# Moving the `weigh_own` product from ScalarE to GpSimd and re-ordering the slot schedule on ScalarE, VectorE and TensorE

A Trainium2 kernel in raw Bass, reviewed for correctness before it was run.

## The reference

~~~python
import numpy as np
import jax
import jax.numpy as jnp
def _softmax(x, axis=-1):
    return jax.nn.softmax(x, axis=axis)
def _gelu(x):
    return jax.nn.gelu(x, approximate=True)
def _silu(x):
    return jax.nn.silu(x)
def _sigmoid(x):
    return jax.nn.sigmoid(x)
def _layernorm(x, axis=-1, eps=1e-5):
    m = jnp.mean(x, axis=axis, keepdims=True)
    v = jnp.var(x, axis=axis, keepdims=True)
    return (x - m) / jnp.sqrt(v + eps)
def _scatter_add(tgt, idx, src, axis=0):
    return tgt.at[idx].add(src)
def _segment_sum(src, seg, n):
    return jax.ops.segment_sum(src, seg, n)
kernel_name = 'mk_conv_seq_d1_conv_nchw256_f40d03'
def setup_inputs(seed: int = 0):
    np.random.seed(seed)
    _w = jnp.asarray
    def _rec_inputs():
        import jax
        import jax.numpy as jnp
        _gk = jax.random.key(seed)
        x = 7.22e-05 + 1 * jax.random.normal(jax.random.fold_in(_gk, 1), (16, 256, 64, 32), jnp.float32)
        return x
    x = _rec_inputs()
    def _L0_conv_setup():
        import jax, jax.numpy as jnp
        import numpy as np
        B, C, H, W = (16, 256, 64, 32)
        HID = C // 8
        NEG = -9000000000000000.0
        def _spatial_adj(h, w):
            ii, jj = np.meshgrid(np.arange(h), np.arange(w), indexing='ij')
            pi, pj = (ii.reshape(-1), jj.reshape(-1))
            di = np.abs(pi[:, None] - pi[None, :])
            dj = np.abs(pj[:, None] - pj[None, :])
            return (di <= 1) & (dj <= 1) & ~((di == 0) & (dj == 0))
        def _channel_adj(c):
            i = np.arange(c)
            return np.abs(i[:, None] - i[None, :]) == 1
        def _bn_relu(y, g, b, m, v):
            inv = g / jnp.sqrt(v + 1e-05)
            return jax.nn.relu(y * inv[:, None, None] + (b - m * inv)[:, None, None])
        key = jax.random.key(seed)
        ks = jax.random.split(key, 12)
        return {'x': jax.random.normal(ks[0], (B, C, H, W), dtype=jnp.float32), 'wa': jax.random.normal(ks[1], (HID, C), dtype=jnp.float32) * 0.05, 'ga': jax.random.uniform(ks[2], (HID,), dtype=jnp.float32) + 0.5, 'ba': jax.random.normal(ks[3], (HID,), dtype=jnp.float32) * 0.1, 'ma': jnp.zeros((HID,), dtype=jnp.float32), 'va': jnp.ones((HID,), dtype=jnp.float32), 'ws': jax.random.normal(ks[4], (HID, C), dtype=jnp.float32) * 0.05, 'gs': jax.random.uniform(ks[5], (HID,), dtype=jnp.float32) + 0.5, 'bs': jax.random.normal(ks[6], (HID,), dtype=jnp.float32) * 0.1, 'ms': jnp.zeros((HID,), dtype=jnp.float32), 'vs': jnp.ones((HID,), dtype=jnp.float32), 'gama': jax.random.uniform(ks[7], (1,), dtype=jnp.float32)}
    _L0_conv_all = _L0_conv_setup()
    _L0_conv_in = {k: v for k, v in _L0_conv_all.items() if k in ('wa', 'ga', 'ba', 'ma', 'va', 'ws', 'gs', 'bs', 'ms', 'vs', 'gama', )}
    del _L0_conv_all
    return {
        "x": x,
        "L0_conv_wa": _L0_conv_in["wa"],
        "L0_conv_ga": _L0_conv_in["ga"],
        "L0_conv_ba": _L0_conv_in["ba"],
        "L0_conv_ma": _L0_conv_in["ma"],
        "L0_conv_va": _L0_conv_in["va"],
        "L0_conv_ws": _L0_conv_in["ws"],
        "L0_conv_gs": _L0_conv_in["gs"],
        "L0_conv_bs": _L0_conv_in["bs"],
        "L0_conv_ms": _L0_conv_in["ms"],
        "L0_conv_vs": _L0_conv_in["vs"],
        "L0_conv_gama": _L0_conv_in["gama"],
    }
def reference(x, L0_conv_wa, L0_conv_ga, L0_conv_ba, L0_conv_ma, L0_conv_va, L0_conv_ws, L0_conv_gs, L0_conv_bs, L0_conv_ms, L0_conv_vs, L0_conv_gama):
    import jax
    import jax.numpy as jnp
    def _L0_conv_ref(x, wa, ga, ba, ma, va, ws, gs, bs, ms, vs, gama):
        import jax, jax.numpy as jnp
        import numpy as np
        B, C, H, W = (16, 256, 64, 32)
        HID = C // 8
        NEG = -9000000000000000.0
        def _spatial_adj(h, w):
            ii, jj = np.meshgrid(np.arange(h), np.arange(w), indexing='ij')
            pi, pj = (ii.reshape(-1), jj.reshape(-1))
            di = np.abs(pi[:, None] - pi[None, :])
            dj = np.abs(pj[:, None] - pj[None, :])
            return (di <= 1) & (dj <= 1) & ~((di == 0) & (dj == 0))
        def _channel_adj(c):
            i = np.arange(c)
            return np.abs(i[:, None] - i[None, :]) == 1
        def _bn_relu(y, g, b, m, v):
            inv = g / jnp.sqrt(v + 1e-05)
            return jax.nn.relu(y * inv[:, None, None] + (b - m * inv)[:, None, None])
        b, c, h, w = x.shape
        n = h * w
        adj = jnp.asarray(_spatial_adj(h, w))
        cadj = jnp.asarray(_channel_adj(c))
        alpha = _bn_relu(jnp.einsum('bchw,oc->bohw', x, wa), ga, ba, ma, va)
        sigma = _bn_relu(jnp.einsum('bchw,oc->bohw', x, ws), gs, bs, ms, vs)
        xf = x.reshape(b, c, n)
        af = alpha.reshape(b, -1, n)
        sf = sigma.reshape(b, -1, n)
        att = jnp.einsum('bkn,bkm->bnm', af, sf)
        att = jax.nn.softmax(jnp.where(adj, att, NEG), axis=2)
        h_s = jnp.einsum('bnm,bcm->bcn', att, xf).reshape(b, c, h, w)
        Gc = jnp.einsum('bcn,bdn->bcd', xf, xf)
        catt = jax.nn.softmax(jnp.where(cadj, Gc, NEG), axis=2)
        h_p = jnp.einsum('bcd,bdn->bcn', catt, xf).reshape(b, c, h, w)
        h_prime = jax.nn.elu(h_s + h_p)
        return (1.0 - gama) * x + gama * h_prime
    def _gn(v, G=32, eps=1e-5):
        B_, C_, H_, W_ = v.shape
        g = v.reshape(B_, G, C_ // G, H_, W_)
        m = jnp.mean(g, axis=(2, 3, 4), keepdims=True)
        s = jnp.var(g, axis=(2, 3, 4), keepdims=True)
        return ((g - m) / jnp.sqrt(s + eps)).reshape(v.shape)
    def _ln_c(v, eps=1e-6):
        m = jnp.mean(v, axis=1, keepdims=True)
        s = jnp.var(v, axis=1, keepdims=True)
        return (v - m) / jnp.sqrt(s + eps)
    def _ln_t(v, eps=1e-5):
        m = jnp.mean(v, axis=-1, keepdims=True)
        s = jnp.var(v, axis=-1, keepdims=True)
        return (v - m) / jnp.sqrt(s + eps)
    def _to_tokens(v):
        B_, C_, H_, W_ = v.shape
        return v.reshape(B_, C_, H_ * W_).transpose(0, 2, 1)
    def _from_tokens(t, like):
        B_, C_, H_, W_ = like.shape
        return t.transpose(0, 2, 1).reshape(B_, C_, H_, W_)
    x = _L0_conv_ref(x, L0_conv_wa, L0_conv_ga, L0_conv_ba, L0_conv_ma, L0_conv_va, L0_conv_ws, L0_conv_gs, L0_conv_bs, L0_conv_ms, L0_conv_vs, L0_conv_gama)
    return x
_drawn_inputs = setup_inputs
def setup_inputs(seed=0):
    import zlib
    import numpy as np
    out = dict(_drawn_inputs(seed))
    spreads = {'L0_conv_ma': (0.0, 0.1),
     'L0_conv_va': (1.0, 0.6),
     'L0_conv_ms': (0.0, 0.3),
     'L0_conv_vs': (1.0, 0.594)}
    factors = {}
    for name, (base, spread) in spreads.items():
        noise = np.random.default_rng([zlib.crc32(name.encode()), seed]).standard_normal(out[name].shape)
        drawn = base * np.exp(spread * noise) if base else spread * noise
        out[name] = jnp.asarray(drawn.astype(out[name].dtype))
    for name, factor in factors.items():
        out[name] = (out[name] * factor).astype(out[name].dtype)
    return out
~~~

## The kernel before

This version passed the check below.

~~~python
from contextlib import ExitStack
import concourse.bass as bass
from concourse import mybir
B, C, H, W = 16, 256, 64, 32
HID = C // 8
P = 128
HALF = C // P
N = H * W
QUARTERS = P // HID
QR = H // QUARTERS
QN = QR * W
WIN = 4 * W
KEYS = WIN // 2
GROUPS = N // WIN
GQ = GROUPS // QUARTERS
STEPS = B * QUARTERS
XBUFS = 3
BLENDS = 4
NEG = -9000000000000000.0
BAND = HID + 1
SHIFT = 64
EDGE, HALO = 128, 384
SPREAD = 112
NEARS = 4 * 16
C_ID, C_DOWN = 0, P
C_BAND = 2 * P
C_END = C_BAND + 3 * BAND
C_MASK = C_END + 4
MASKS = 6 * WIN
C_ALL = C_MASK + MASKS
V_GAMA, V_ONE, V_MINUS = 8, 9, 10
def graph_attention(nc, x, w_t, vectors, constants, out):
    fp32, bf16 = mybir.dt.float32, mybir.dt.bfloat16
    ALU = mybir.AluOpType
    ACT = mybir.ActivationFunctionType
    AX = mybir.AxisListType
    x_img = x.rearrange("b (p h) r w -> b p h (r w)", h=HALF)
    out_img = out.rearrange("b (p h) r w -> b p h (r w)", h=HALF)
    ctx = ExitStack()
    with ctx:
        def sb(name, shape, dt=fp32):
            return ctx.enter_context(nc.sbuf_tensor(name, shape, dt))
        def bank(name):
            return ctx.enter_context(nc.psum_tensor(name, [P, 512], fp32))
        def sem(name):
            return ctx.enter_context(nc.semaphore(name))
        xs = [sb(f"x{j}", [P, HALF, N + 2 * W]) for j in range(XBUFS)]
        near = [sb(f"near{j}", [P, HALF, N]) for j in range(2)]
        upper = [sb(f"upper{j}", [P, GROUPS + 1, C]) for j in range(2)]
        const = sb("const", [P, C_ALL])
        ident_b = sb("ident_b", [P, P], bf16)
        mask_b = sb("mask_b", [P, MASKS], bf16)
        wt = sb("wt", [P, HALF, 2 * HID])
        vec = sb("vec", [P, 11])
        bn = sb("bn", [P, 8, 2])
        mix = sb("mix", [P, 2])
        query = [sb(f"query{j}", [P, QN]) for j in range(2)]
        key = [sb(f"key{j}", [P, QN + 2 * W]) for j in range(2)]
        neg_max = [sb(f"neg_max{i}", [P, GQ]) for i in range(2)]
        row_sum = [sb(f"row_sum{i}", [P, GQ]) for i in range(2)]
        row_inv = [sb(f"row_inv{i}", [P, GQ]) for i in range(2)]
        probs = [sb(f"probs{i}", [P, GQ, WIN]) for i in range(2)]
        probs_t = [sb(f"probs_t{i}", [P, GQ * P]) for i in range(2)]
        band = sb("band", [P, 3, BAND])
        gram = sb("gram", [P, 3])
        gram_e = sb("gram_e", [P, 2, 2])
        pair_max = sb("pair_max", [P, 2])
        gram_d = sb("gram_d", [P, 2, 2])
        gram_x = sb("gram_x", [P, 2, 2])
        pair_sum = sb("pair_sum", [P, 2])
        pair_inv = sb("pair_inv", [P, 2])
        catt = sb("catt", [P, 2, 2])
        elu = [sb(f"elu{i}", [P, HALF, QN]) for i in range(2)]
        blend = [sb(f"blend{i}", [P, HALF, QN]) for i in range(BLENDS)]
        xp = bank("xp")
        score = bank("score")
        et = bank("et")
        gb = bank("gb")
        z = [[bank(f"z{i}{h}") for h in range(HALF)] for i in range(2)]
        const_in = sem("const_in")
        ident_in = sem("ident_in")
        x_in = [[sem(f"x_in{j}{q}") for q in range(QUARTERS)] for j in range(XBUFS)]
        near_in = [[sem(f"near_in{j}{q}") for q in range(QUARTERS)] for j in range(2)]
        stored = [sem(f"stored{i}") for i in range(BLENDS)]
        pads_done = sem("pads_done")
        near_zero = sem("near_zero")
        casts_done = sem("casts_done")
        bn_step = sem("bn_step")
        bn_var = sem("bn_var")
        bn_root = sem("bn_root")
        bn_done = sem("bn_done")
        z_open = sem("z_open")
        xt_done = sem("xt_done")
        xt_out = sem("xt_out")
        query_done = sem("query_done")
        query_out = sem("query_out")
        key_done = sem("key_done")
        key_out = sem("key_out")
        halo_done = sem("halo_done")
        halo_out = sem("halo_out")
        score_done = sem("score_done")
        max_done = sem("max_done")
        exp_done = sem("exp_done")
        inv_done = sem("inv_done")
        norm_done = sem("norm_done")
        pt_done = sem("pt_done")
        pt_out = sem("pt_out")
        gram_done = sem("gram_done")
        gram_step = sem("gram_step")
        gram_side = sem("gram_side")
        shift_done = sem("shift_done")
        gram_ready = sem("gram_ready")
        gram_exp = sem("gram_exp")
        catt_done = sem("catt_done")
        product_done = sem("product_done")
        mix_done = sem("mix_done")
        z_half = sem("z_half")
        z_done = sem("z_done")
        ez_done = sem("ez_done")
        elu_done = sem("elu_done")
        gama_done = sem("gama_done")
        keep_done = sem("keep_done")
        blend_done = sem("blend_done")
        block = ctx.enter_context(nc.Block())
        ident = const[:, C_ID:C_ID + P]
        slots = range(-QUARTERS, STEPS + 3)
        def real(s):
            return 0 <= s < STEPS
        def cols(q):
            return slice(W + q * QN, W + (q + 1) * QN)
        @block.sync
        def _(sp):
            def load_x(b, q):
                if b >= XBUFS:
                    s = (b - XBUFS) * QUARTERS + q
                    sp.wait_ge(halo_done, b - XBUFS + 1)
                    sp.wait_ge(product_done, 2 * s + 2)
                    sp.wait_ge(keep_done, s + 1)
                    sp.wait_ge(near_in[(b - XBUFS) % 2][q], NEARS * ((b - XBUFS) // 2 + 1))
                sp.dma_start(xs[b % XBUFS][:, :, cols(q)], x_img[b][:, :, q * QN:(q + 1) * QN])\
                    .then_inc(x_in[b % XBUFS][q], 16)
            def build_near(b, q):
                sp.wait_ge(x_in[b % XBUFS][q], 16 * (b // XBUFS + 1))
                if b >= 2:
                    sp.wait_ge(mix_done, 2 * ((b - 2) * QUARTERS + q) + 2)
                j, signal = b % 2, near_in[b % 2][q]
                xb = xs[b % XBUFS]
                for lo, hi in ((0, SPREAD), (SPREAD, P - 1)):
                    sp.dma_start(near[j][lo + 1:hi + 1, 0, q * QN:(q + 1) * QN], xb[lo:hi, 1, cols(q)]).then_inc(signal, 16)
                    sp.dma_start(near[j][lo:hi, 1, q * QN:(q + 1) * QN], xb[lo + 1:hi + 1, 0, cols(q)]).then_inc(signal, 16)
            def store(s):
                sp.wait_ge(blend_done, s + 1)
                q = s % QUARTERS
                sp.dma_start(out_img[s // QUARTERS, :, :, q * QN:(q + 1) * QN], blend[s % BLENDS][:, :, :])\
                    .then_inc(stored[s % BLENDS], 16)
            sp.dma_start(const[:, 0:C_BAND], constants[:, 0:C_BAND]).then_inc(ident_in, 16)
            load_x(0, 0)
            sp.dma_start(vec[:, :], vectors).then_inc(const_in, 16)
            sp.dma_start(wt[:, :, :], w_t).then_inc(const_in, 16)
            for q in range(1, QUARTERS):
                load_x(0, q)
            sp.dma_start(const[:, C_BAND:], constants[:, C_BAND:]).then_inc(const_in, 16)
            sp.wait_ge(near_zero, 2)
            for t in slots:
                b, q = t // QUARTERS, t % QUARTERS
                if b + 2 < B:
                    load_x(b + 2, q)
                if b + 1 < B:
                    build_near(b + 1, q)
                if real(t - 3):
                    store(t - 3)
            for i in range(BLENDS):
                sp.wait_ge(stored[i], 16 * (STEPS // BLENDS))
        @block.gpsimd
        def _(pool):
            def keep_x(s):
                b, q = s // QUARTERS, s % QUARTERS
                if s == 0:
                    pool.wait_ge(bn_var, 1)
                pool.wait_ge(x_in[b % XBUFS][q], 16 * (b // XBUFS + 1))
                if s >= BLENDS:
                    pool.wait_ge(stored[s % BLENDS], 16 * (s // BLENDS))
                nc.gpsimd.tensor_scalar(blend[s % BLENDS][:, :, :], xs[b % XBUFS][:, :, cols(q)], mix[:, 0:1], mix[:, 1:2],
                                        ALU.mult, ALU.add).then_inc(keep_done, 1)
            def add_elu(s):
                pool.wait_ge(keep_done, s + 1)
                pool.wait_ge(gama_done, s + 1)
                nc.gpsimd.tensor_tensor(blend[s % BLENDS][:, :, :], elu[s % 2][:, :, :], blend[s % BLENDS][:, :, :],
                                        ALU.add).then_inc(blend_done, 1)
            for j in range(XBUFS):
                nc.gpsimd.memset(xs[j][:, :, 0:W], 0.0).then_inc(pads_done, 1)
                nc.gpsimd.memset(xs[j][:, :, W + N:], 0.0).then_inc(pads_done, 1)
            for j in range(2):
                nc.gpsimd.memset(near[j][:, :, :], 0.0).then_inc(near_zero, 1)
            for t in slots:
                if real(t - 1):
                    keep_x(t - 1)
                if real(t - 3):
                    add_elu(t - 3)
        @block.scalar
        def _(act):
            def move_xt(b, q, i):
                g = GQ * q + 2 * i
                act.wait_ge(xt_done, 2 * QUARTERS * b + 2 * q + i + 1)
                if b >= 2:
                    act.wait_ge(z_done, (b - 2) * QUARTERS + q + 1)
                nc.scalar.activation(upper[b % 2][:, g:g + 2, :], xp[:, :].rearrange("p (v c) -> p v c", v=2),
                                     ACT.Copy).then_inc(xt_out, 1)
            def move_query(b):
                act.wait_ge(query_done, b + 1)
                nc.scalar.activation(query[b % 2][:, :], gb[:, :], ACT.Relu, bias=bn[:, 7, 0:1], scale=bn[:, 6, 0:1])\
                    .then_inc(query_out, 1)
            def move_key(b):
                act.wait_ge(key_done, b + 1)
                nc.scalar.activation(key[b % 2][:, W:W + QN], gb[:, :], ACT.Relu, bias=bn[:, 7, 1:2],
                                     scale=bn[:, 6, 1:2]).then_inc(key_out, 1)
            def move_halo(b):
                act.wait_ge(halo_done, b + 1)
                nc.scalar.activation(key[b % 2][:, :].rearrange("p (r w) -> p r w", w=W)[:, 0:QR + 2:QR + 1, :],
                                     gb[:, HALO:HALO + 2 * W].rearrange("p (r w) -> p r w", w=W), ACT.Relu,
                                     bias=bn[:, 7, 1:2], scale=bn[:, 6, 1:2]).then_inc(halo_out, 1)
                if b >= 2:
                    act.wait_ge(z_done, (b - 1) * QUARTERS)
                nc.scalar.activation(upper[b % 2][0:KEYS, GROUPS, :], gb[0:KEYS, EDGE:EDGE + C], ACT.Copy)\
                    .then_inc(halo_out, 1)
            def exp_scores(s):
                act.wait_ge(max_done, s + 1)
                if s >= 2:
                    act.wait_ge(pt_done, s - 1)
                for v in range(GQ):
                    last = nc.scalar.activation(probs[s % 2][:, v, :], score[:, v * WIN:(v + 1) * WIN], ACT.Exp,
                                                bias=neg_max[s % 2][:, v:v + 1], accum_out=row_sum[s % 2][:, v:v + 1])
                last.then_inc(exp_done, 1)
            def exp_gram(b):
                act.wait_ge(gram_ready, b + 1)
                nc.scalar.activation(gram_x[:, :, :], gram_d[:, :, :], ACT.Exp).then_inc(gram_exp, 1)
            def weigh_own(s, h):
                b, q = s // QUARTERS, s % QUARTERS
                act.wait_ge(catt_done, b + 1)
                if s < 2:
                    act.wait_ge(z_open, 1)
                if s >= 2:
                    act.wait_ge(elu_done, 2 * (s - 2) + h + 1)
                nc.scalar.activation(z[s % 2][h][:, :], xs[b % XBUFS][:, 1 - h, cols(q)], ACT.Identity,
                                     scale=catt[:, h, 1 - h:2 - h], bias=vec[:, V_ONE:V_ONE + 1]).then_inc(product_done, 1)
            def exp_z(s, h):
                act.wait_ge(z_done, s + 1)
                if s >= 2:
                    act.wait_ge(blend_done, s - 1)
                nc.scalar.activation(elu[s % 2][:, h, :], z[s % 2][h][:, :], ACT.Exp, bias=vec[:, V_MINUS:V_MINUS + 1])\
                    .then_inc(ez_done, 1)
            def times_gama(s):
                act.wait_ge(elu_done, 2 * s + 2)
                nc.scalar.activation(elu[s % 2][:, :, :], elu[s % 2][:, :, :], ACT.Identity,
                                     scale=vec[:, V_GAMA:V_GAMA + 1]).then_inc(gama_done, 1)
            act.wait_ge(bn_var, 1)
            nc.scalar.activation(bn[:, 1, :], bn[:, 0, :], ACT.Sqrt).then_inc(bn_root, 1)
            act.wait_ge(bn_done, 1)
            for t in slots:
                b, q = t // QUARTERS, t % QUARTERS
                if b + 1 < B:
                    move_xt(b + 1, q, 0)
                for h in range(HALF):
                    if real(t - 3):
                        exp_z(t - 3, h)
                if real(t):
                    exp_scores(t)
                if b + 1 < B:
                    move_xt(b + 1, q, 1)
                if q == 1 and 0 <= b < B:
                    exp_gram(b)
                if q == 2 and b + 1 < B:
                    move_query(b + 1)
                if q == 3 and b + 1 < B:
                    move_key(b + 1)
                for h in range(HALF):
                    if real(t - 1):
                        weigh_own(t - 1, h)
                if real(t - 3):
                    times_gama(t - 3)
                if q == 3 and b + 1 < B:
                    move_halo(b + 1)
        @block.vector
        def _(dve):
            steps = [0]
            def chain(ins):
                steps[0] += 1
                ins.then_inc(bn_step, 1)
                dve.wait_ge(bn_step, steps[0])
            gram_steps = [0]
            def then(ins):
                gram_steps[0] += 1
                ins.then_inc(gram_step, 1)
                dve.wait_ge(gram_step, gram_steps[0])
            def maxima(s):
                dve.wait_ge(score_done, s + 1)
                nc.vector.reduce_max(neg_max[s % 2][:, :], score[:, :].rearrange("p (v m) -> p v m", m=WIN), AX.X,
                                     negate=True).then_inc(max_done, 1)
            def normalise(s):
                dve.wait_ge(exp_done, s + 1)
                nc.vector.reciprocal(row_inv[s % 2][:, :], row_sum[s % 2][:, :]).then_inc(inv_done, 1)
                dve.wait_ge(inv_done, s + 1)
                nc.vector.tensor_tensor(probs[s % 2][:, :, :], probs[s % 2][:, :, :],
                                        row_inv[s % 2][:, :].unsqueeze(2).to_broadcast([P, GQ, WIN]),
                                        ALU.mult).then_inc(norm_done, 1)
            def move_probs(s):
                dve.wait_ge(pt_done, s + 1)
                if s >= 2:
                    dve.wait_ge(z_done, s - 1)
                nc.vector.tensor_copy(probs_t[s % 2][:, :], et[:, :]).then_inc(pt_out, 1)
            def mix_channels(s, h):
                b, q = s // QUARTERS, s % QUARTERS
                dve.wait_ge(near_in[b % 2][q], NEARS * (b // 2 + 1))
                dve.wait_ge(product_done, 2 * s + h + 1)
                zh = z[s % 2][h]
                nc.vector.scalar_tensor_tensor(zh[:, :], near[b % 2][:, h, q * QN:(q + 1) * QN], catt[:, h, h:h + 1],
                                               zh[:, :], ALU.mult, ALU.add).then_inc(mix_done, 1)
            def elu_out(s, h):
                dve.wait_ge(ez_done, 2 * s + h + 1)
                nc.vector.scalar_tensor_tensor(elu[s % 2][:, h, :], elu[s % 2][:, h, :], 1.0, z[s % 2][h][:, :],
                                               ALU.min, ALU.max).then_inc(elu_done, 1)
            def gram_pick(b):
                dve.wait_ge(gram_done, b + 1)
                then(nc.vector.tensor_tensor(band[:, :, :], const[:, C_BAND:C_BAND + 3 * BAND]
                                             .rearrange("p (l k) -> p l k", l=3),
                                             gb[:, 0:BAND].unsqueeze(1).to_broadcast([P, 3, BAND]),
                                             ALU.mult))
                nc.vector.reduce_sum(gram[:, :], band[:, :, :], AX.X).then_inc(gram_side, 1)
            def gram_softmax_in(b):
                dve.wait_ge(gram_side, b + 1)
                flat = gram_e[:, :, :].rearrange("p s l -> p (s l)")
                nc.vector.tensor_tensor(flat[:, 0:3], gram[:, :], const[:, C_END:C_END + 3], ALU.add)
                dve.wait_ge(shift_done, b + 1)
                then(nc.vector.tensor_tensor(flat[:, 3:4], gb[:, SHIFT:SHIFT + 1], const[:, C_END + 3:C_END + 4],
                                             ALU.add))
                then(nc.vector.reduce_max(pair_max[:, :], gram_e[:, :, :], AX.X))
                nc.vector.tensor_tensor(gram_d[:, :, :], gram_e[:, :, :],
                                        pair_max[:, :].unsqueeze(2).to_broadcast([P, 2, 2]),
                                        ALU.subtract).then_inc(gram_ready, 1)
            def gram_softmax_out(b):
                dve.wait_ge(gram_exp, b + 1)
                then(nc.vector.reduce_sum(pair_sum[:, :], gram_x[:, :, :], AX.X))
                then(nc.vector.reciprocal(pair_inv[:, :], pair_sum[:, :]))
                nc.vector.tensor_tensor(catt[:, :, :], gram_x[:, :, :],
                                        pair_inv[:, :].unsqueeze(2).to_broadcast([P, 2, 2]),
                                        ALU.mult).then_inc(catt_done, 1)
            dve.wait_ge(ident_in, 16)
            nc.vector.tensor_copy(ident_b[:, :], ident).then_inc(casts_done, 1)
            dve.wait_ge(const_in, 48)
            nc.vector.tensor_copy(mask_b[:, :], const[:, C_MASK:C_MASK + MASKS]).then_inc(casts_done, 1)
            part = vec[:, 0:8].rearrange("p (s n) -> p n s", s=2)
            chain(nc.vector.tensor_scalar(bn[:, 0, :], part[:, 3, :], 1e-5, None, ALU.add))
            nc.vector.tensor_scalar(mix[:, 0:1], vec[:, 8:9], -1.0, 1.0, ALU.mult, ALU.add)
            nc.vector.tensor_scalar(mix[:, 1:2], vec[:, 8:9], -1.0, None, ALU.mult).then_inc(bn_var, 1)
            dve.wait_ge(bn_root, 1)
            chain(nc.vector.reciprocal(bn[:, 2, :], bn[:, 1, :]))
            chain(nc.vector.tensor_tensor(bn[:, 3, :], bn[:, 0, :], bn[:, 2, :], ALU.mult))
            chain(nc.vector.tensor_tensor(bn[:, 4, :], bn[:, 1, :], bn[:, 3, :], ALU.add))
            chain(nc.vector.tensor_scalar(bn[:, 3, :], bn[:, 4, :], 0.5, None, ALU.mult))
            chain(nc.vector.reciprocal(bn[:, 5, :], bn[:, 3, :]))
            chain(nc.vector.tensor_tensor(bn[:, 6, :], part[:, 0, :], bn[:, 5, :], ALU.mult))
            chain(nc.vector.tensor_tensor(bn[:, 2, :], part[:, 2, :], bn[:, 6, :], ALU.mult))
            nc.vector.tensor_tensor(bn[:, 7, :], part[:, 1, :], bn[:, 2, :], ALU.subtract).then_inc(bn_done, 1)
            for t in slots:
                b, q = t // QUARTERS, t % QUARTERS
                if q == 1 and 0 <= b < B:
                    gram_softmax_in(b)
                if real(t):
                    maxima(t)
                for h in range(HALF):
                    if real(t - 3):
                        elu_out(t - 3, h)
                if q == 1 and 0 <= b < B:
                    gram_softmax_out(b)
                if real(t):
                    normalise(t)
                if q == 0 and 0 <= b < B:
                    gram_pick(b)
                if real(t - 1):
                    move_probs(t - 1)
                for h in range(HALF):
                    if real(t - 1):
                        mix_channels(t - 1, h)
        @block.tensor
        def _(pe):
            def mm(o, l, r, start, stop, **kw):
                return nc.tensor.matmul(o, l, r, start=start, stop=stop, skip_group_check=True, **kw)
            def transpose_x(b, q, i):
                xb = xs[b % XBUFS]
                pe.wait_ge(x_in[b % XBUFS][q], 16 * (b // XBUFS + 1))
                if b + q + i > 0:
                    pe.wait_ge(xt_out, 2 * QUARTERS * b + 2 * q + i)
                for v in range(2):
                    at0 = (GQ * q + 2 * i + v) * WIN
                    for h in range(HALF):
                        last = nc.tensor.transpose(xp[:, v * C + h * P:v * C + (h + 1) * P], xb[:, h, at0:at0 + WIN], ident)
                last.then_inc(xt_done, 1)
            def project(b, weights, signal):
                xb = xs[b % XBUFS]
                for h in range(HALF):
                    for q in range(QUARTERS):
                        last = mm(gb[q * HID:(q + 1) * HID, :], wt[:, h, weights], xb[:, h, cols(q)],
                                  h == 0, h == HALF - 1, tile_position=(0, q * HID))
                last.then_inc(signal, 1)
            def project_query(b):
                pe.wait_ge(x_in[b % XBUFS][QUARTERS - 1], 16 * (b // XBUFS + 1))
                if b > 0:
                    pe.wait_ge(gram_ready, b)
                project(b, slice(0, HID), query_done)
            def project_key(b):
                pe.wait_ge(query_out, b + 1)
                project(b, slice(HID, 2 * HID), key_done)
            def edges(b):
                xb = xs[b % XBUFS]
                pe.wait_ge(key_out, b + 1)
                for h in range(HALF):
                    nc.tensor.transpose(gb[0:KEYS, EDGE + h * P:EDGE + (h + 1) * P],
                                        xb[:, h, GROUPS * WIN:GROUPS * WIN + KEYS], ident)
                for h in range(HALF):
                    rows = xb[:, h, :].rearrange("p (r w) -> p r w", w=W)
                    for q in range(QUARTERS):
                        last = mm(gb[q * HID:(q + 1) * HID, HALO:HALO + 2 * W], wt[:, h, HID:],
                                  rows[:, q * QR:q * QR + QR + 2:QR + 1, :],
                                  h == 0, h == HALF - 1, tile_position=(0, q * HID))
                last.then_inc(halo_done, 1)
            def gram_band(b):
                pe.wait_ge(xt_out, 2 * QUARTERS * (b + 1))
                pe.wait_ge(halo_out, 2 * (b + 1))
                for g in range(GROUPS + 1):
                    k = P if g < GROUPS else KEYS
                    for blk in range(P // HID):
                        mine, other = blk * HID, P + blk * HID - 1
                        last = mm(gb[mine:mine + HID, 0:BAND], upper[b % 2][0:k, g, mine:mine + HID],
                                  upper[b % 2][0:k, g, other:other + BAND], g == 0, g == GROUPS, tile_position=(0, mine))
                last.then_inc(gram_done, 1)
            def shift_gram(b):
                pe.wait_ge(gram_side, b + 1)
                mm(gb[:, SHIFT:SHIFT + 1], const[:, C_DOWN:C_DOWN + P], gram[:, 0:1], True, True)\
                    .then_inc(shift_done, 1)
            def scores(s):
                b, q = s // QUARTERS, s % QUARTERS
                pe.wait_ge(halo_out, 2 * (b + 1))
                if s > 0:
                    pe.wait_ge(exp_done, s)
                m0 = (q > 0) * WIN + (q == QUARTERS - 1) * WIN
                mm(score[:, :], ident_b[:, :], mask_b[:, m0:m0 + GQ * WIN], True, False)
                rows = slice(q * HID, (q + 1) * HID)
                for v in range(GQ):
                    k0 = v * WIN
                    own = query[b % 2][rows, k0:k0 + KEYS]
                    low = query[b % 2][rows, k0 + KEYS:k0 + WIN]
                    mm(score[0:64, k0:k0 + WIN], own, key[b % 2][rows, k0:k0 + WIN],
                       False, True, tile_position=(q * HID, 0))
                    mm(score[64:P, k0:k0 + KEYS], low, key[b % 2][rows, k0 + WIN:k0 + WIN + KEYS],
                       False, True, tile_position=(q * HID, 64))
                    last = mm(score[64:P, k0 + KEYS:k0 + WIN], low, key[b % 2][rows, k0 + KEYS:k0 + WIN],
                              False, True, tile_position=(q * HID, 64))
                last.then_inc(score_done, 1)
            def transpose_probs(s):
                pe.wait_ge(norm_done, s + 1)
                if s > 0:
                    pe.wait_ge(pt_out, s)
                for v in range(GQ):
                    last = nc.tensor.transpose(et[:, v * P:(v + 1) * P], probs[s % 2][:, v, :], ident)
                last.then_inc(pt_done, 1)
            def z_sums(s, phase):
                b, q = s // QUARTERS, s % QUARTERS
                if phase == 0:
                    pe.wait_ge(pt_out, s + 1)
                    pe.wait_ge(mix_done, 2 * s + 2)
                else:
                    pe.wait_ge(z_half, s + 1)
                up, pt = upper[b % 2], probs_t[s % 2]
                def add(row, h, g, lo, hi):
                    return mm(z[s % 2][h][:, lo:hi], up[row:row + KEYS, GQ * q + g, h * P:(h + 1) * P],
                              pt[row:row + KEYS, lo:hi], False, True, tile_position=(row, 0))
                even, odd = phase, 1 - phase
                add(0, even, 0, 0, KEYS)
                for g in range(GQ):
                    add(64, odd, g, g * WIN, (g + 1) * WIN)
                    last = add(0, even, g + 1, g * WIN + KEYS, min((g + 1) * WIN + KEYS, QN))
                last.then_inc(z_done if phase else z_half, 1)
            pe.wait_ge(ident_in, 16)
            pe.wait_ge(pads_done, 2 * XBUFS)
            for t in slots:
                b, q = t // QUARTERS, t % QUARTERS
                if b + 1 < B:
                    transpose_x(b + 1, q, 0)
                if t == 0:
                    pe.wait_ge(casts_done, 2)
                    for i in range(2):
                        for h in range(HALF):
                            last = mm(z[i][h][:, :], ident_b[:, :], mask_b[:, 0:QN], True, True)
                    last.then_inc(z_open, 1)
                if q == 0 and real(t - 2):
                    z_sums(t - 2, 0)
                if real(t):
                    scores(t)
                if q == 0 and 0 <= b < B:
                    gram_band(b)
                if q > 0 and real(t - 2):
                    z_sums(t - 2, 0)
                if b + 1 < B:
                    transpose_x(b + 1, q, 1)
                if real(t - 1):
                    transpose_probs(t - 1)
                if q == 2 and b + 1 < B:
                    if b < 0:
                        pe.wait_ge(const_in, 48)
                    project_query(b + 1)
                if q == 3 and b + 1 < B:
                    project_key(b + 1)
                if real(t - 2):
                    z_sums(t - 2, 1)
                if q == 0 and 0 <= b < B:
                    shift_gram(b)
                if q == 3 and b + 1 < B:
                    edges(b + 1)
def shape_constants():
    import numpy as np
    const = np.zeros((P, C_ALL), np.float32)
    i = np.arange(P)
    const[i, C_ID + i] = 1.0
    const[i[1:], C_DOWN + i[:-1]] = 1.0
    const[i, C_BAND + i % HID] = 1.0
    const[0, C_BAND] = 0.0
    for n in range(1, 3):
        const[i, C_BAND + n * BAND + i % HID + 1] = 1.0
    const[0, C_END] = NEG
    const[P - 1, C_END + 3] = NEG
    kind, query_row, query_col = i // KEYS, (i // W) % 2 + 1, i % W
    key_row, key_col = np.arange(WIN) // W, np.arange(WIN) % W
    key_row = (key_row + 2 * kind[:, None]) % 4
    di = abs(query_row[:, None] - key_row)
    dj = abs(query_col[:, None] - key_col)
    near = (di <= 1) & (dj <= 1) & ~((di == 0) & (dj == 0))
    for n in range(6):
        inside = np.ones((P, WIN), bool)
        if n == 0:
            inside &= ~((kind[:, None] == 0) & (key_row == 0))
        if n == 5:
            inside &= ~((kind[:, None] == 1) & (key_row == 3))
        const[:, C_MASK + n * WIN:C_MASK + (n + 1) * WIN] = np.where(near & inside, 0.0, NEG)
    return const
def kernel(**inputs):
    import numpy as np
    import concourse.bacc as bacc
    from concourse.bass_utils import run_bass_kernel_spmd
    a = {name.replace("L0_conv_", ""): np.asarray(v) for name, v in inputs.items()}
    w_t = np.concatenate([a["wa"], a["ws"]], axis=0).T.reshape(P, HALF, 2 * HID)
    norms = np.stack([a[n + s] for s in "as" for n in "gbmv"], axis=1)
    vectors = np.concatenate([np.tile(norms, (QUARTERS, 1)), np.tile(a["gama"].reshape(1, 1), (P, 1)),
                              np.tile(np.array([[1.0, -1.0]], np.float32), (P, 1))], axis=1)
    arrays = {"x_dram": a["x"], "w_dram": w_t, "vectors_dram": vectors, "constants_dram": shape_constants()}
    arrays = {name: np.ascontiguousarray(v) for name, v in arrays.items()}
    nc = bacc.Bacc("TRN2", target_bir_lowering=False, num_devices=1)
    args = [nc.dram_tensor(name, v.shape, mybir.dt.from_np(v.dtype), kind="ExternalInput").ap()
            for name, v in arrays.items()]
    out = nc.dram_tensor("out_dram", (B, C, H, W), mybir.dt.float32, kind="ExternalOutput").ap()
    graph_attention(nc, *args, out)
    result = run_bass_kernel_spmd(nc, [arrays], core_ids=[0])
    return result.results[0]["out_dram"]
~~~

## The change

The change takes load off ScalarE. The product of `xs[:, 1 - h]`, the adjacent channel in the same partition, with its attention weight, plus one, is now a GpSimd `tensor_scalar` into a double-buffered SBUF tile `product`. VectorE then adds the `near` term and writes `z` in PSUM once. The pipeline is re-ordered so that `elu` work comes first in a slot and the projections of the next image start one slot earlier on TensorE, with `edges` moved ahead of `z_sums(t - 2, 1)` in its slot. The constant columns for 1 and -1 in `vec` give way to immediates.

~~~diff
--- before.py
+++ after.py
@@ -27,9 +27,9 @@
 C_END = C_BAND + 3 * BAND
 C_MASK = C_END + 4
 MASKS = 6 * WIN
 C_ALL = C_MASK + MASKS
-V_GAMA, V_ONE, V_MINUS = 8, 9, 10
+V_GAMA = 8
 def graph_attention(nc, x, w_t, vectors, constants, out):
     fp32, bf16 = mybir.dt.float32, mybir.dt.bfloat16
     ALU = mybir.AluOpType
     ACT = mybir.ActivationFunctionType
@@ -50,9 +50,9 @@
         const = sb("const", [P, C_ALL])
         ident_b = sb("ident_b", [P, P], bf16)
         mask_b = sb("mask_b", [P, MASKS], bf16)
         wt = sb("wt", [P, HALF, 2 * HID])
-        vec = sb("vec", [P, 11])
+        vec = sb("vec", [P, 9])
         bn = sb("bn", [P, 8, 2])
         mix = sb("mix", [P, 2])
         query = [sb(f"query{j}", [P, QN]) for j in range(2)]
         key = [sb(f"key{j}", [P, QN + 2 * W]) for j in range(2)]
@@ -69,8 +69,9 @@
         gram_x = sb("gram_x", [P, 2, 2])
         pair_sum = sb("pair_sum", [P, 2])
         pair_inv = sb("pair_inv", [P, 2])
         catt = sb("catt", [P, 2, 2])
+        product = [sb(f"product{i}", [P, HALF, QN]) for i in range(2)]
         elu = [sb(f"elu{i}", [P, HALF, QN]) for i in range(2)]
         blend = [sb(f"blend{i}", [P, HALF, QN]) for i in range(BLENDS)]
         xp = bank("xp")
         score = bank("score")
@@ -181,8 +182,16 @@
                 if s >= BLENDS:
                     pool.wait_ge(stored[s % BLENDS], 16 * (s // BLENDS))
                 nc.gpsimd.tensor_scalar(blend[s % BLENDS][:, :, :], xs[b % XBUFS][:, :, cols(q)], mix[:, 0:1], mix[:, 1:2],
                                         ALU.mult, ALU.add).then_inc(keep_done, 1)
+            def weigh_own(s):
+                b, q = s // QUARTERS, s % QUARTERS
+                pool.wait_ge(catt_done, b + 1)
+                if s >= 2:
+                    pool.wait_ge(mix_done, 2 * (s - 2) + 2)
+                for h in range(HALF):
+                    nc.gpsimd.tensor_scalar(product[s % 2][:, h, :], xs[b % XBUFS][:, 1 - h, cols(q)],
+                                            catt[:, h, 1 - h:2 - h], 1.0, ALU.mult, ALU.add).then_inc(product_done, 1)
             def add_elu(s):
                 pool.wait_ge(keep_done, s + 1)
                 pool.wait_ge(gama_done, s + 1)
                 nc.gpsimd.tensor_tensor(blend[s % BLENDS][:, :, :], elu[s % 2][:, :, :], blend[s % BLENDS][:, :, :],
@@ -194,8 +203,9 @@
                 nc.gpsimd.memset(near[j][:, :, :], 0.0).then_inc(near_zero, 1)
             for t in slots:
                 if real(t - 1):
                     keep_x(t - 1)
+                    weigh_own(t - 1)
                 if real(t - 3):
                     add_elu(t - 3)
         @block.scalar
         def _(act):
@@ -233,22 +243,13 @@
                 last.then_inc(exp_done, 1)
             def exp_gram(b):
                 act.wait_ge(gram_ready, b + 1)
                 nc.scalar.activation(gram_x[:, :, :], gram_d[:, :, :], ACT.Exp).then_inc(gram_exp, 1)
-            def weigh_own(s, h):
-                b, q = s // QUARTERS, s % QUARTERS
-                act.wait_ge(catt_done, b + 1)
-                if s < 2:
-                    act.wait_ge(z_open, 1)
-                if s >= 2:
-                    act.wait_ge(elu_done, 2 * (s - 2) + h + 1)
-                nc.scalar.activation(z[s % 2][h][:, :], xs[b % XBUFS][:, 1 - h, cols(q)], ACT.Identity,
-                                     scale=catt[:, h, 1 - h:2 - h], bias=vec[:, V_ONE:V_ONE + 1]).then_inc(product_done, 1)
             def exp_z(s, h):
                 act.wait_ge(z_done, s + 1)
                 if s >= 2:
                     act.wait_ge(blend_done, s - 1)
-                nc.scalar.activation(elu[s % 2][:, h, :], z[s % 2][h][:, :], ACT.Exp, bias=vec[:, V_MINUS:V_MINUS + 1])\
+                nc.scalar.activation(elu[s % 2][:, h, :], z[s % 2][h][:, :], ACT.Exp, bias=-1.0)\
                     .then_inc(ez_done, 1)
             def times_gama(s):
                 act.wait_ge(elu_done, 2 * s + 2)
                 nc.scalar.activation(elu[s % 2][:, :, :], elu[s % 2][:, :, :], ACT.Identity,
@@ -257,28 +258,25 @@
             nc.scalar.activation(bn[:, 1, :], bn[:, 0, :], ACT.Sqrt).then_inc(bn_root, 1)
             act.wait_ge(bn_done, 1)
             for t in slots:
                 b, q = t // QUARTERS, t % QUARTERS
+                for h in range(HALF):
+                    if real(t - 3):
+                        exp_z(t - 3, h)
                 if b + 1 < B:
                     move_xt(b + 1, q, 0)
-                for h in range(HALF):
-                    if real(t - 3):
-                        exp_z(t - 3, h)
+                if q == 2 and b + 1 < B:
+                    move_query(b + 1)
+                if q == 3 and b + 1 < B:
+                    move_key(b + 1)
+                if real(t - 3):
+                    times_gama(t - 3)
+                if q == 1 and 0 <= b < B:
+                    exp_gram(b)
                 if real(t):
                     exp_scores(t)
                 if b + 1 < B:
                     move_xt(b + 1, q, 1)
-                if q == 1 and 0 <= b < B:
-                    exp_gram(b)
-                if q == 2 and b + 1 < B:
-                    move_query(b + 1)
-                if q == 3 and b + 1 < B:
-                    move_key(b + 1)
-                for h in range(HALF):
-                    if real(t - 1):
-                        weigh_own(t - 1, h)
-                if real(t - 3):
-                    times_gama(t - 3)
                 if q == 3 and b + 1 < B:
                     move_halo(b + 1)
         @block.vector
         def _(dve):
@@ -311,11 +309,13 @@
             def mix_channels(s, h):
                 b, q = s // QUARTERS, s % QUARTERS
                 dve.wait_ge(near_in[b % 2][q], NEARS * (b // 2 + 1))
                 dve.wait_ge(product_done, 2 * s + h + 1)
-                zh = z[s % 2][h]
-                nc.vector.scalar_tensor_tensor(zh[:, :], near[b % 2][:, h, q * QN:(q + 1) * QN], catt[:, h, h:h + 1],
-                                               zh[:, :], ALU.mult, ALU.add).then_inc(mix_done, 1)
+                if s < 2:
+                    dve.wait_ge(z_open, 1)
+                nc.vector.scalar_tensor_tensor(z[s % 2][h][:, :], near[b % 2][:, h, q * QN:(q + 1) * QN],
+                                               catt[:, h, h:h + 1], product[s % 2][:, h, :],
+                                               ALU.mult, ALU.add).then_inc(mix_done, 1)
             def elu_out(s, h):
                 dve.wait_ge(ez_done, 2 * s + h + 1)
                 nc.vector.scalar_tensor_tensor(elu[s % 2][:, h, :], elu[s % 2][:, h, :], 1.0, z[s % 2][h][:, :],
                                                ALU.min, ALU.max).then_inc(elu_done, 1)
@@ -362,23 +362,23 @@
             chain(nc.vector.tensor_tensor(bn[:, 2, :], part[:, 2, :], bn[:, 6, :], ALU.mult))
             nc.vector.tensor_tensor(bn[:, 7, :], part[:, 1, :], bn[:, 2, :], ALU.subtract).then_inc(bn_done, 1)
             for t in slots:
                 b, q = t // QUARTERS, t % QUARTERS
+                for h in range(HALF):
+                    if real(t - 3):
+                        elu_out(t - 3, h)
                 if q == 1 and 0 <= b < B:
                     gram_softmax_in(b)
                 if real(t):
                     maxima(t)
-                for h in range(HALF):
-                    if real(t - 3):
-                        elu_out(t - 3, h)
+                if real(t - 1):
+                    move_probs(t - 1)
                 if q == 1 and 0 <= b < B:
                     gram_softmax_out(b)
+                if q == 0 and 0 <= b < B:
+                    gram_pick(b)
                 if real(t):
                     normalise(t)
-                if q == 0 and 0 <= b < B:
-                    gram_pick(b)
-                if real(t - 1):
-                    move_probs(t - 1)
                 for h in range(HALF):
                     if real(t - 1):
                         mix_channels(t - 1, h)
         @block.tensor
@@ -503,20 +503,20 @@
                 if b + 1 < B:
                     transpose_x(b + 1, q, 1)
                 if real(t - 1):
                     transpose_probs(t - 1)
-                if q == 2 and b + 1 < B:
+                if q == 1 and b + 1 < B:
                     if b < 0:
                         pe.wait_ge(const_in, 48)
                     project_query(b + 1)
+                if q == 2 and b + 1 < B:
+                    project_key(b + 1)
                 if q == 3 and b + 1 < B:
-                    project_key(b + 1)
+                    edges(b + 1)
                 if real(t - 2):
                     z_sums(t - 2, 1)
                 if q == 0 and 0 <= b < B:
                     shift_gram(b)
-                if q == 3 and b + 1 < B:
-                    edges(b + 1)
 def shape_constants():
     import numpy as np
     const = np.zeros((P, C_ALL), np.float32)
     i = np.arange(P)
@@ -548,10 +548,9 @@
     from concourse.bass_utils import run_bass_kernel_spmd
     a = {name.replace("L0_conv_", ""): np.asarray(v) for name, v in inputs.items()}
     w_t = np.concatenate([a["wa"], a["ws"]], axis=0).T.reshape(P, HALF, 2 * HID)
     norms = np.stack([a[n + s] for s in "as" for n in "gbmv"], axis=1)
-    vectors = np.concatenate([np.tile(norms, (QUARTERS, 1)), np.tile(a["gama"].reshape(1, 1), (P, 1)),
-                              np.tile(np.array([[1.0, -1.0]], np.float32), (P, 1))], axis=1)
+    vectors = np.concatenate([np.tile(norms, (QUARTERS, 1)), np.tile(a["gama"].reshape(1, 1), (P, 1))], axis=1)
     arrays = {"x_dram": a["x"], "w_dram": w_t, "vectors_dram": vectors, "constants_dram": shape_constants()}
     arrays = {name: np.ascontiguousarray(v) for name, v in arrays.items()}
     nc = bacc.Bacc("TRN2", target_bir_lowering=False, num_devices=1)
     args = [nc.dram_tensor(name, v.shape, mybir.dt.from_np(v.dtype), kind="ExternalInput").ap()
~~~

## The check

The check is the build for the chip, then a run in the instruction-level simulator with its race detector on. The run must end, and the outputs must be finite and agree with the reference within bounds. The ways it can end:

A. it passes
B. a data race: two accesses to the same memory (SBUF, PSUM or DRAM) that nothing orders, a PSUM bank conflict among them
C. a semaphore race: a wait that different increments can meet, or an increment or clear that is not ordered with a wait and can change what the wait sees
D. deadlock or hang: instructions wait on each other for ever, whether the build finds the cycle, the simulator stops, or the run times out
E. NaN or inf turns up in an output or on the way
F. wrong values: finite, but they differ from the reference by more than the check allows
G. a read of memory that was never written or still holds another tile's data, or an access out of bounds
H. the build refuses the kernel: no space, an operand or instruction that the hardware rules do not allow, or a check of the builder such as low-precision accumulation
I. the chip stops the program with an error

## The review, before the run

**New `product` buffers.** GpSimd writes them after `pool.wait_ge(mix_done, 2 * (s - 2) + 2)`, so both halves of step s-2 have been read. VectorE reads after `product_done >= 2s+h+1`. GpSimd increments twice per step in order, which matches the counts in `mix_channels` and `load_x`. `keep_x(s)` runs just before on the same queue and waits for the `x_in` quarter. Safe.

**`catt`.** `weigh_own` waits `catt_done >= b+1`. The overwrite in slot 4b+5 follows `mix_channels(4b+3, 1)`, which waited for the last GpSimd read. Safe.

**`z` banks.** The old `elu_done` wait is gone. In slot s+1 VectorE runs `elu_out(s-2, h)` first, which waits for `ez_done`, so ScalarE's read is finished. VectorE's own read precedes its write in queue order. In the last slot only that order protects it, but it is write-after-read on one in-order engine. `z_open` is waited on for s < 2, and PE still waits `mix_done >= 2s+2`. Safe.

**`gb` bank.** The chain `gram_ready` → query → `query_out` → key → `key_out` → edges → `halo_out` → `gram_band` is intact. `project_query` for the next image now shares slot q=1 with `gram_softmax_in`, whose `shift_done` comes from slot q=0. Safe.

**Deadlock.** Walking slot t:
- `maxima(t)` needs `scores(t)`, which needs `exp_done` from slot t-1.
- `move_probs(t-1)` needs `transpose_probs(t-1)`, which needs `normalise(t-1)` from the slot before.
- `times_gama` needs `elu_out`, the first VectorE work of the slot.
- `shift_gram` needs `gram_pick`, which now sits behind `move_probs`; its PE transposes come earlier in the PE slot.
- `edges` at q=3 needs `move_key`, which needs only the key projection of slot q=2.

No cycle found.

**Space and numerics.** `product` adds 8 KiB per partition. The total is about 171 KiB, below the roughly 208 KiB usable. The +1 shift and exp(z-1) are unchanged. `bias=-1.0` is a legal immediate for the instruction; whether the builder accepts it on Exp is a small build risk.

**Reads of `xs` by TensorE: the least trusted place.** `project` reads `xb[:, h, cols(q)]` for all four quarters. Each quarter is a separate DMA with its own semaphore, `x_in[j][q]`. `project_query` waits only on `x_in[b % XBUFS][QUARTERS - 1]`. The other quarters were covered by the `transpose_x` calls already issued on PE.

At the old place, q == 2, PE had transposed quarters 0, 1 and 2, so the wait on quarter 3 completed the set. At the new place, `if q == 1 and b + 1 < B:`, PE has waited for quarters 0 and 1 only. With the explicit wait on 3, nothing covers quarter 2.

For image 0 this is t = -3. PE has waited on `ident_in`, `pads_done`, `x_in[0][0]`, `x_in[0][1]`, `xt_out`, `const_in` and `x_in[0][3]`. ScalarE and VectorE behind `xt_out` waited only on constants and PE. SP waits on `x_in[0][2]` only in `build_near(0, 2)`, at t = -2, and no signal leads from there to PE in time. The matmuls with `cols(2)` are therefore unordered with that DMA's write.

`load_x(0, 2)` is issued before `load_x(0, 3)` on the same queue, but that gives no order. The Trainium skill, "DMA: Bandwidth & Descriptors", says that DMAs on one queue are not ordered in completion and that only the full semaphore count shows the data has landed. Later images have the same hole: `build_near(b+1, 2)` is one slot after the projection. Values may well come out right in the simulator, since quarter 2 is issued earlier, but a happens-before detector should report the pair.

Chances: A 8%, B 76%, C 2%, D 3%, E 1%, F 1%, G 2%, H 6%, I 1%.
Forecast: B

## The result

The version failed with a data race.

~~~text
RaceCondition: Single-core race (core 0)
WRITE(z10) without proper synchronization with prior op READ(z10) which is DVE instruction #661, but this WRITE is only synchronized with DVE instructions through #660.
Prior Instruction I-4415 : DVE TensorScalarPtr wait:S[ez_done]>=123 out=[dt.float32@elu1_set:[[1024, 128], [1, 512]]] in=[dt.float32@elu1_set:[[1024, 128], [1, 512]], 1, dt.float32@z10_set:[[512, 128], [1, 512]]] op0=AluOpType.min reverse0=False op1=AluOpType.max reverse1=False apply_transpose=False is_tensor_scalar_addr=False is_scalar_tensor_tensor=True is_tensor_tensor_scan=False negate_second_output=False  update:S[elu_done]++1
Current Instruction I-4423 : DVE TensorScalarPtr wait:S[product_done]>=127 out=[dt.float32@z10_set:[[512, 128], [1, 512]]] in=[dt.float32@near1_set+1536:[[4096, 128], [1, 512]], dt.float32@catt_set:[[4, 128], [1, 1]], dt.float32@product1_set:[[1024, 128], [1, 512]]] op0=AluOpType.mult reverse0=False op1=AluOpType.add reverse1=False apply_transpose=False is_tensor_scalar_addr=False is_scalar_tensor_tensor=True is_tensor_tensor_scan=False negate_second_output=False  update:S[mix_done]++1
~~~

## The repair

A later version passed the same check. Against the failing version:

~~~diff
--- before.py
+++ after.py
@@ -312,6 +312,8 @@
                 dve.wait_ge(product_done, 2 * s + h + 1)
                 if s < 2:
                     dve.wait_ge(z_open, 1)
+                else:
+                    dve.wait_ge(elu_done, 2 * (s - 2) + h + 1)
                 nc.vector.scalar_tensor_tensor(z[s % 2][h][:, :], near[b % 2][:, h, q * QN:(q + 1) * QN],
                                                catt[:, h, h:h + 1], product[s % 2][:, h, :],
                                                ALU.mult, ALU.add).then_inc(mix_done, 1)
~~~

## Why

**The pair.** The write waits for `product_done` at 127. `mix_channels` waits for `2 * s + h + 1`, so this is s = 63, h = 0. The operands `near1_set+1536` (3 × 512, quarter 3 of an odd image), `product1_set` and `z10_set` agree. The read waits for `ez_done` at 123, so it is `elu_out(61, 0)`. Both use `z[1][0]`, and both run on VectorE in slot t = 64.

**What was lost.** Before the change, ScalarE's `weigh_own` wrote `z` first. It waited for `act.wait_ge(elu_done, 2 * (s - 2) + h + 1)`. VectorE then waited for `product_done`, so its write to `z` came after a completion signal of the old `elu_out`. The change moved `weigh_own` to GpSimd with the target `product`. It now waits only for `catt_done` and `mix_done`. `mix_channels` became the first writer of the new `z`, and no wait in it names `elu_out`. Its own waits are `near_in`, `product_done` and, for s < 2, `z_open`.

**Why earlier slots were clean.** In slots 3 to 63, `normalise(t)` stands between `elu_out(t - 3, h)` and `mix_channels(t - 1, h)`. Its `dve.wait_ge(inv_done, s + 1)` waits for VectorE's own reciprocal, which was issued after `elu_out`. That wait covers the earlier VectorE instructions, though it was written for another purpose.

**Slot 64.** Here `real(64)` is false, so `maxima` and `normalise` are absent. The image index is 16, so the gram work is absent too. VectorE runs `elu_out(61, 0)`, `elu_out(61, 1)`, `move_probs(63)`, `mix_channels(63, 0)`, `mix_channels(63, 1)`. No wait in this slot names a VectorE completion as late as `elu_out`.

**The number 660.** `elu_out(61, 0)` opens the slot, so the instruction before it is `mix_channels(62, 1)`. On TensorE in slot 64, `z_sums(62, 0)` waits for `mix_done` at 126, which is that instruction. `transpose_probs(63)` follows it in the queue, and `move_probs(63)` waits for its `pt_done`. VectorE is therefore known complete through `mix_channels(62, 1)` and no further. This fits "through #660" against read #661.

**The repair.** The two lines `else:` and `dve.wait_ge(elu_done, 2 * (s - 2) + h + 1)` restore the lost edge on the writing engine. For s = 63, h = 0 the value is 123, the count that `elu_out(61, 0)` brings. For h = 1 it is 124, which covers the like pair on `z[1][1]`; the output names one pair and does not mention this one. The wait cannot block for ever, since `elu_out` stands earlier in the same queue. It is a real completion order, and the version that has it passed the check. For s from 2 to 62 it repeats what the `inv_done` wait already gave.

**Not the cause.** The repair leaves `project_query` at q == 1 with its single wait on `x_in[b % XBUFS][QUARTERS - 1]`, and the repaired version passed. So the check did not object to the missing wait on quarter 2. The output does not say whether that is because it treats copies on one queue as ordered.

## On a chip

Harm is unlikely, though nothing shown measures it. The Trainium skill, "VectorE: DVE Perf Modes", reports stale results for a same-engine read after write with no semaphore, removed by one intervening VectorE op; this is a write after a read, and by the code two VectorE instructions stand between each read and its write. That page gives no figure for a write after a read, so a semaphore is the order to rely on.

## The review in hindsight

The letter was right and the cause was wrong. The review went through the `z` banks, noticed the removed wait ("The old `elu_done` wait is gone") and even found the slot, then closed it: "In the last slot only that order protects it, but it is write-after-read on one in-order engine." It assumed that queue order on VectorE counts as order. The code hints against that: `chain`, `then` and `dve.wait_ge(inv_done, s + 1)` all make VectorE wait on its own semaphores, though mostly before a read of what VectorE has just written.

The named cause, quarter 2 of `xs` in `project_query`, survived unchanged into the version that passed. The review cited the DMA page for the claim that one queue gives no order in completion. That page also says the increment on each SDMA engine lands only after that engine's earlier writes. Both copies have 128 partitions outermost, so by the page's rule each uses 16 engines. The full count on quarter 3 would then cover quarter 2, which was issued earlier on the same queue. The review did not work this out, and no run shown measures it; the order that the page offers a kernel author is still a copy's completion semaphore.

## What to carry to other kernels

When a first write to a reused buffer moves from one engine to another, list every wait the old writer carried and find each again at the new writer. Queue order between these two VectorE instructions did not satisfy this race detector, even for a write after a read, so attach a semaphore wait to the pair. Walk the draining slots separately: a wait written for another step may order the pair on every trip until that step is skipped.
